# A change to a kernel

A Trainium2 kernel in raw Bass. Each change is traced through the code before it is run; then its result is given, and at the end why.

## The inputs

From the reference program:

~~~python
kernel_name = 'mk_recurrent_d1_jaxref_r4_b70172'
_drawn_inputs = setup_inputs
def setup_inputs(seed: int=0):
    np.random.seed(seed)
    _w = jnp.asarray
    def _L0_attn_setup():
        import jax, jax.numpy as jnp
        import numpy as np
        NUM_HEADS = 16
        key = jax.random.key(seed)
        ks = jax.random.split(key, 11)
        B, S, D = (4, 256, 256)
        M = 128
        hd = D // NUM_HEADS
        s = 0.02
        return {'x': jax.random.normal(ks[0], (B, S, D), jnp.float32), 'Wq': jax.random.normal(ks[1], (D, D), jnp.float32) * s, 'bq': jax.random.normal(ks[2], (D,), jnp.float32) * s, 'Wk': jax.random.normal(ks[3], (D, D), jnp.float32) * s, 'bk': jax.random.normal(ks[4], (D,), jnp.float32) * s, 'Wv': jax.random.normal(ks[5], (D, D), jnp.float32) * s, 'bv': jax.random.normal(ks[6], (D,), jnp.float32) * s, 'Wo': jax.random.normal(ks[7], (D, D), jnp.float32) * s, 'bo': jax.random.normal(ks[8], (D,), jnp.float32) * s, 'rel_k': jax.random.normal(ks[9], (2 * M + 1, hd), jnp.float32), 'rel_v': jax.random.normal(ks[10], (2 * M + 1, hd), jnp.float32)}
    _L0_attn_in = _L0_attn_setup()
    def _L0_ffn_setup():
        import jax, jax.numpy as jnp
        import numpy as np
        D = 256
        H = 1024
        E = 8
        B, N = (2, 512)
        key = jax.random.key(seed)
        ks = jax.random.split(key, 5)
        x = jax.random.normal(ks[0], (B, N, D), dtype=jnp.float32)
        W1 = jax.random.normal(ks[1], (E, D, H), dtype=jnp.float32) / np.sqrt(D)
        W2 = jax.random.normal(ks[2], (E, H, D), dtype=jnp.float32) / np.sqrt(H)
        Wg = jax.random.normal(ks[3], (D, E), dtype=jnp.float32) / np.sqrt(D)
        bg = jax.random.normal(ks[4], (E,), dtype=jnp.float32) * 0.01
        return {'x': x, 'W1': W1, 'W2': W2, 'Wg': Wg, 'bg': bg}
    _L0_ffn_in = _L0_ffn_setup()
    _d = {'L0_attn_x': _L0_attn_in['x'], 'L0_attn_Wq': _L0_attn_in['Wq'], 'L0_attn_bq': _L0_attn_in['bq'], 'L0_attn_Wk': _L0_attn_in['Wk'], 'L0_attn_bk': _L0_attn_in['bk'], 'L0_attn_Wv': _L0_attn_in['Wv'], 'L0_attn_bv': _L0_attn_in['bv'], 'L0_attn_Wo': _L0_attn_in['Wo'], 'L0_attn_bo': _L0_attn_in['bo'], 'L0_attn_rel_k': _L0_attn_in['rel_k'], 'L0_attn_rel_v': _L0_attn_in['rel_v'], 'L0_ffn_W1': _L0_ffn_in['W1'], 'L0_ffn_W2': _L0_ffn_in['W2'], 'L0_ffn_Wg': _L0_ffn_in['Wg'], 'L0_ffn_bg': _L0_ffn_in['bg']}
    _x0 = _d['L0_attn_x']
    _d['L0_attn_x'] = jax.random.normal(jax.random.fold_in(jax.random.key(seed), 1), (2, 2048, 256), dtype=_x0.dtype)
    del _x0
    return _d
def setup_inputs(seed=0):
    import zlib
    import numpy as np
    out = dict(_drawn_inputs(seed))
    spreads = {}
    factors = {'L0_attn_Wq': 4.998,
     'L0_attn_bq': 8.0,
     'L0_attn_Wk': 8.0,
     'L0_attn_bk': 64.0,
     'L0_attn_Wv': 8.0,
     'L0_attn_bv': 25.07,
     'L0_attn_bo': 7.984,
     'L0_attn_rel_k': 4.4,
     'L0_ffn_bg': 7.518}
    for name, (base, spread) in spreads.items():
        noise = np.random.default_rng([zlib.crc32(name.encode()), seed]).standard_normal(out[name].shape)
        drawn = base * np.exp(spread * noise) if base else spread * noise
        out[name] = jnp.asarray(drawn.astype(out[name].dtype))
    for name, factor in factors.items():
        out[name] = (out[name] * factor).astype(out[name].dtype)
    return out
~~~

## The kernel

This version passes the check below. Parts that the changes do not touch are left out, as marked.

~~~python
from contextlib import ExitStack
import concourse.bass as bass
from concourse import mybir
F32 = mybir.dt.float32
BF16 = mybir.dt.bfloat16
I32 = mybir.dt.int32
ALU = mybir.AluOpType
ACT = mybir.ActivationFunctionType
AX_X = mybir.AxisListType.X
P = 128
B, S, D = 2, 2048, 256
HEADS, HD = 16, 16
NBH = HEADS * B
NB = S // P
TILES = B * S // P
DC = D // P
M = 128
NE, FF = 8, 1024
FC = FF // P
XT = TILES + NE - 1
RING = 3
OUT_ROWS = (TILES + RING) * P
EPS = 1e-5
SCALE = HD ** -0.5
LOWEST = -3.0e38
NO_KEY = -1.0e9
TERMS = 3
KTERM = (2, 1, 0, 1, 0, 0)
RUNS = (3, 2, 1)
ROWS = sum(RUNS) * HD
SHIFTS = 6
ALLROWS = ROWS + SHIFTS
BAND = 3 * P
RELS = 2 * M + 1
WIN = 4 * P
NEARW = 2 * M
CH = 4
# ... lines 38 to 44 stand in the diff
    out = []
    for b in blocks:
# ... lines 47 to 51 left out
def wait(eng, sem, value):
    if not (isinstance(value, int) and value <= 0):
        eng.wait_ge(sem, value)
def chain(eng, sem):
    count = [0]
    def link(ins):
        count[0] += 1
# ... lines 59 to 65 stand in the diff
    PAIRS = CHUNKS // 2
    CTOK = CT * P
# ... lines 68 to 70 left out
    with ExitStack() as ctx:
        def sb(name, shape, dt):
            return ctx.enter_context(nc.sbuf_tensor(name, shape, dt))
        def sem(name):
            return ctx.enter_context(nc.semaphore(name))
# ... lines 76 to 92 left out
        rkT = sb("rkT", [HD, RELS], F32)
        rk_terms = sb("rk_terms", [HD, 3, RELS], BF16)
# ... lines 95 to 100 stand in the diff
        rk_in = sem("rk_in")
        rk_link = sem("rk_link")
# ... lines 103 to 120 left out
        vg_evac = sem("vg_evac")
# ... lines 122 to 131 left out
        with nc.Block() as block:
# ... lines 133 to 167 left out
            @block.gpsimd
            def _(pool):
                pool.memset(con["ident"][:, :], 0.0).then_inc(ident_set, 1)
                pool.memset(con["ident_bf"][:, :], 0.0).then_inc(ident_set, 1)
                pool.wait_ge(ident_set, 2)
# ... lines 173 to 178 stand in the diff
                        c0 = pair_i * 2
                        stacks_out(pool, 1, c0, 0)
                        stacks_out(pool, 1, c0 + 1, 1)
                    pool.wait_ge(vg_evac, NB * (b + 1))
                    pool.dma_start(v_pairs[b], v_all[:, :, NB * b:NB * (b + 1), :].rearrange("p h t d -> p h (t d)")).then_inc(v_out, 16)
                pool.wait_ge(v_out, 16 * B)
            @block.vector
            def _(dve):
                v = nc.vector
                def relative_keys():
                    link = chain(dve, rk_link)
# ... lines 190 to 257 left out
                with dve.Fori(1, PAIRS) as pair_i:
                    c0 = pair_i * 2
                    normalise(c0, 0, pair_i * 16)
                    products(c0 - 1, 1)
# ... lines 262 to 267 stand in the diff
                    act.wait_ge(var_ready, part + 1)
                    nc.scalar.activation(std[:, tiles], var[:, tiles], ACT.Sqrt).then_inc(std_ready, 1)
                def turn(c, half):
                    wait(act, vg_mm, c * CT - CT)
                    for k in range(CT):
                        act.wait_ge(tr_mm, c * CT + k + 1)
                        nc.scalar.activation(xT[half][:, :, k * P:(k + 1) * P], tp[k % 2][:, 0:D].rearrange("p (c m) -> p c m", c=DC),
                                             ACT.Copy).then_inc(xT_evac, 1)
# ... lines 276 to 307 left out
            def _(pe):
# ... lines 309 to 324 left out
                def values(c, half):
                    for k in range(CT):
                        wait(pe, vg_evac, c * CT + k - 1)
                        for d in range(DC):
                            mm = nc.tensor.matmul(pv[k % 2][:, 0:D + NE], xT[half][:, d, k * P:(k + 1) * P], wvg[:, d, :],
# ... lines 330 to 337 left out
                with pe.Fori(1, PAIRS) as pair_i:
# ... lines 339 to 342 left out
                    queries_keys(c0, 0)
                    turn(c0 + 1, 1)
# ... lines 345 to 446 stand in the diff
            return ctx.enter_context(nc.sbuf_tensor(name, shape, dt))
        def sem(name):
            return ctx.enter_context(nc.semaphore(name))
        def two(name, shape, dt):
            return [sb(f"{name}{i}", shape, dt) for i in range(2)]
        q_front = two("q_front", [ROWS, S], BF16)
        k_front = two("k_front", [ROWS, S], BF16)
        q_back = two("q_back", [ALLROWS, S], BF16)
# ... lines 455 to 459 left out
        pwin_T = sb("pwin_T", [P, 2, S], F32)
        left_T = sb("left_T", [P, NB, P], F32)
        left_mask = sb("left_mask", [P, P], BF16)
        probs_T = two("probs_T", [P, S], F32)
        v_far = [two(f"v_far{k}", [P, NB, 32], F32) for k in range(2)]
# ... lines 465 to 467 left out
        part = sb("part", [P, NB, 3, CH], F32)
        lm = sb("lm", [P, CH, 3], F32)
# ... lines 470 to 476 stand in the diff
        tok_i = sb("tok_i", [P, TILES, 2], I32)
        outT = pwin_T[:, 0, S - CW:S]
        v_raw = pwin_T[:, 1, S - CW:S - CW + NB * HD].rearrange("p (i d) -> p i d", d=HD)
        ps1 = [ctx.enter_context(nc.psum_tensor(f"ps1_{i}", [P, 512], F32)) for i in range(2)]
        pst = [ctx.enter_context(nc.psum_tensor(f"pst{i}", [P, 512], F32)) for i in range(2)]
        pout = ctx.enter_context(nc.psum_tensor("pout", [P, 512], F32))
        prel = ctx.enter_context(nc.psum_tensor("prel", [P, 512], F32))
# ... lines 484 to 490 stand in the diff
        qf_in = [sem(f"qf_in{i}") for i in range(2)]
        kf_in = [sem(f"kf_in{i}") for i in range(2)]
        back_in = [sem(f"back_in{i}") for i in range(2)]
        v_in = sem("v_in")
        v_built = sem("v_built")
        s1_mm = sem("s1_mm")
        s1_used = sem("s1_used")
        r_mm = sem("r_mm")
        r_evac = sem("r_evac")
# ... lines 500 to 507 left out
        rows_tp = sem("rows_tp")
        rows_copied = sem("rows_copied")
# ... lines 510 to 517 left out
        winT_mm = sem("winT_mm")
        winT_evac = sem("winT_evac")
        left_ready = sem("left_ready")
        near_pv = sem("near_pv")
        all_pv = sem("all_pv")
        out_evac = sem("out_evac")
        back_mm = sem("back_mm")
# ... lines 525 to 531 left out
        class Step:
            def __init__(self, hb, off):
                self.dn, self.s = divmod(off, NB)
                self.hb = hb
                self.par = self.dn % 2
                self.head = hb + self.dn // 2
                self.n = hb * 2 + self.dn
                self.r, self.g = divmod(self.s, CH)
                self.valid = not isinstance(hb, int) or 0 <= self.n < NBH
            def count(self, per, more):
                return self.sum(2 * per, self.dn * per + more)
            def count2(self, per, more):
                return self.sum(per, self.dn // 2 * per + more)
            def sum(self, per, more):
                return self.hb * per + more if more else (self.hb - 1) * per + per
# ... lines 547 to 554 left out
        def pieces(j, g, gap_right, gap_left):
            blocks = range(CH * g, CH * g + CH)
            sel = dict(right=[i for i in blocks if i <= j - gap_right], left=[i for i in blocks if i >= j + gap_left])
            return [(kind, (at[0] - CH * g) * P, (at[-1] + 1 - CH * g) * P) for kind, at in sel.items() if at]
        def far_pieces(j, g):
            return pieces(j, g, 2, 2)
        def all_pieces(j, g):
            return pieces(j, g, 0, 1)
# ... lines 563 to 569 stand in the diff
                def step(hb, off):
                    if at_start(hb) and off == 1 - NB:
                        sp.dma_start(rv_ends[:, 0, :], io["rel_v"][0, :].partition_broadcast(P)).then_inc(const_in, 16)
                        sp.dma_start(rv_ends[:, 1, :], io["rel_v"][2 * M, :].partition_broadcast(P)).then_inc(const_in, 16)
                        sp.wait_ge(const_set, 1)
                        sp.dma_start(rv_win[:, 0, 0:HD], io["rel_v"][0:M, :]).then_inc(const_in, 16)
                        sp.dma_start(rv_win[:, 1, 0:HD], io["rel_v"][M:2 * M, :]).then_inc(const_in, 16)
                        sp.wait_ge(const_set, CONSTS + 3)
# ... lines 578 to 635 left out
                def load_stack(stack, t, of_keys, x, loaded):
                    row = 0
                    for n in RUNS:
                        first = (TERMS - n) * HD if of_keys else 0
# ... lines 640 to 647 left out
            @block.gpsimd
            def _(pool):
                pool.memset(rv_win[:, :, :], 0.0).then_inc(const_set, 1)
                pool.memset(zero[:, :, :], 0.0).then_inc(const_set, 1)
# ... lines 652 to 657 stand in the diff
                    for v in (v_far[0][p], v_far[1][p]):
                        pool.memset(v[:, :, HD:HD + 1], 1.0)
                        pool.memset(v[:, :, HD + 1:32], 0.0).then_inc(const_set, 1)
                pool.memset(left_mask[:, :], 1.0).then_inc(const_set, 1)
                pool.memset(rv_left[:, :], 0.0).then_inc(const_set, 1)
                pool.wait_ge(const_set, CONSTS)
                pool.affine_select(out=left_mask[:, :], in_=left_mask[:, :], compare_op=ALU.is_gt, fill=0.0, base=0,
                                   pattern=[[1, P]], channel_multiplier=-1).then_inc(const_set, 1)
                pool.wait_ge(const_in, 16 * 4)
                nc.gpsimd.tensor_tensor(rv_left[:, 0:HD], rv_ends[:, 0, :], rv_ends[:, 1, :], ALU.subtract).then_inc(const_set, 1)
                nc.gpsimd.tensor_tensor(rv_win[:, :, 0:HD], rv_win[:, :, 0:HD], rv_ends[:, :, :], ALU.subtract).then_inc(const_set, 1)
# ... lines 669 to 672 left out
                def step(hb, off):
                    w = Step(hb, off - LAG_T - 1)
                    if w.valid:
# ... lines 676 to 679 left out
                        nc.gpsimd.tensor_tensor(left_T[:, w.s, :], own, left_mask[:, :], ALU.mult).then_inc(left_ready, 1)
                    y = Step(hb, off - 4)
                    if off % CH == 0 and y.valid:
# ... lines 683 to 689 stand in the diff
                                                rmax[y.par][:, four].unsqueeze(2).to_broadcast([P, CH, 2]), ALU.subtract).then_inc(shift_link, 1)
                        pool.wait_ge(shift_link, k + 1)
                        copied(t[:, :, :, 0], sh[:, :, :]).then_inc(shift_link, 1)
                        pool.wait_ge(shift_link, k + 2)
                        nc.gpsimd.tensor_tensor(sh[:, :, :], sh[:, :, :], t[:, :, :, 0], ALU.subtract).then_inc(shift_link, 1)
# ... lines 695 to 697 left out
                        nc.gpsimd.tensor_tensor(sh[:, :, :], sh[:, :, :], t[:, :, :, 1], ALU.subtract).then_inc(shift_link, 1)
# ... lines 699 to 736 left out
            def _(pe):
                def step(hb, off):
                    a = Step(hb, off)
                    t = Step(hb, off - LAG_T)
                    x = Step(hb, off + LAG_R)
                    w = Step(hb, off - LAG_T - 1)
                    y = Step(hb, off - 6)
                    o = Step(hb, off - LAG_O)
                    ended = Step(hb, off - LAG_T - 2)
# ... lines 746 to 759 stand in the diff
                        mm.then_inc(back_mm, 1)
                    def weighted(g, c0, c1, values, probs, first=False):
                        return nc.tensor.matmul(pout[32 * g:32 * g + 32, c0:c1], values, probs, start=first, stop=False, skip_group_check=True)
                    def left_values():
                        for g in range(CH):
                            mm = weighted(g, 0, CW, rv_left[:, :], left_T[:, CH * g:CH * g + CH, :].rearrange("p i c -> p (i c)"))
                        return mm
                    def near_values(b):
                        for g in range(CH):
                            mm = weighted(g, 0, CW, rv_win[:, b, :], pwin_T[:, b, g * CW:(g + 1) * CW])
                        return mm
                    def turn_band_and_window():
# ... lines 772 to 774 left out
                        for i in bl:
                            b = t.s - i + 1
                            mm = nc.tensor.transpose(pband[:, (i - t.s + 1) * P:(i - t.s + 2) * P], band[t.par][:, i, b * P:(b + 1) * P], con["ident"][:, :])
                        mm.then_inc(bandT_mm, 1)
# ... lines 779 to 786 stand in the diff
                    def key_values():
                        if w.s == 0:
                            pe.wait_ge(v_built, w.count(1, 1))
# ... lines 790 to 792 left out
                        values = dict(right=v_far[1][w.par], left=v_far[0][w.par])
                        for nth in range(2):
                            for g in range(CH):
                                ps = all_pieces(w.s, g)
                                if nth < len(ps):
                                    kind, c0, c1 = ps[nth]
                                    mm = weighted(g, c0, c1, values[kind][:, w.s, :], probs_T[w.s % 2][:, g * CW + c0:g * CW + c1],
                                                  first=(w.s == 0 and nth == 0))
# ... lines 801 to 807 left out
                    for u in range(CH):
# ... lines 809 to 815 left out
                        if t.valid:
# ... lines 817 to 819 left out
                            for kind, c0, c1 in far_pieces(t.s, u):
                                k = dict(right=k_right, left=k_left)[kind][t.par]
                                mm = nc.tensor.matmul(pst[u % 2][:, c0:c1], k[:, t.s * P:(t.s + 1) * P], q_back[t.par][:, u * CW + c0:u * CW + c1],
                                                      start=True, stop=True)
                            mm.then_inc(st_mm, 1)
                        if u == 0 and ended.s == NB - 1 and ended.valid:
                            pe.wait_ge(left_ready, ended.count(16, 16))
                            left_values().then_inc(all_pv, 1)
                        if u == 1 and x.valid:
                            if x.s == 0:
                                pe.wait_ge(qf_in[x.par], x.count2(48, 48))
# ... lines 831 to 844 stand in the diff
                            turn_back()
                loop(step)
            @block.vector
            def _(dve):
                for p in range(2):
                    nc.vector.memset(k_left[p][ROWS:ALLROWS, :], 0.0).then_inc(shift_set, 1)
                    nc.vector.memset(k_right[p][ROWS:ALLROWS, :], 1.0).then_inc(shift_set, 1)
                dve.wait_ge(shift_set, 4)
                for p in range(2):
                    nc.vector.memset(k_left[p][ROWS:ROWS + 3, :], 1.0).then_inc(shift_set, 1)
                    nc.vector.memset(k_right[p][ROWS:ROWS + 3, :], 0.0).then_inc(shift_set, 1)
                dve.wait_ge(const_set, CONSTS + 3)
                def step(hb, off):
# ... lines 858 to 863 stand in the diff
                        dve.wait_ge(s1_used, last.count(64, 16 * last.r + 16))
                        nc.vector.tensor_reduce(lm[:, :, :], part[:, four, :, :], AX_X, ALU.max).then_inc(max_link, 1)
                    def add_relative():
                        dve.wait_ge(max_link, links + 1)
                        dve.wait_ge(ends_done, last.count(4, last.r + 1))
                        nc.vector.tensor_tensor(lm[:, :, :], lm[:, :, :], rel_ends[last.par][:, four, :], ALU.add).then_inc(max_link, 1)
                    def row_maxima():
                        dve.wait_ge(max_link, links + 2)
                        wait(dve, shift_ready, last.count(4, last.r + 1 - 8))
# ... lines 873 to 878 stand in the diff
                        if a.valid:
                            dve.wait_ge(s1_mm, a.count(64, 4 * a.s + u + 1))
                            blocks = range(CH * u, CH * u + CH)
                            parts = [(0, [j for j in blocks if j <= i - 2]), (1, [j for j in blocks if j >= i + 2]),
                                     (2, [j for j in blocks if abs(j - i) <= 1])]
                            for kind, sel in [(kind, sel) for kind, sel in parts if sel]:
                                src = ps1[u % 2][:, (sel[0] - CH * u) * P:(sel[-1] + 1 - CH * u) * P]
                                peak = part[:, a.s, kind, u:u + 1]
                                if kind == 2:
                                    b = sel[0] - i + 1
                                    dst = band[a.par][:, a.s, b * P:(b + len(sel)) * P]
                                    ins = nc.vector.tensor_tensor_reduce(dst, src, dst, 1.0, LOWEST, ALU.add, ALU.max, peak)
                                else:
                                    ins = nc.vector.tensor_reduce(peak, src, AX_X, ALU.max)
# ... lines 893 to 898 stand in the diff
                        rv = rden[:, :].rearrange("p (r g) -> p r g", r=CH)
                        dve.wait_ge(back_mm, o.count(1, 1))
                        nc.vector.reciprocal(rv, back[:, :, :, HD]).then_inc(den_ready, 1)
                        dve.wait_ge(den_ready, o.count(1, 1))
                        dst = attn[:, o.n, :, :].rearrange("p (g r) d -> p r g d", g=CH)
                        nc.vector.tensor_tensor(dst, back[:, :, :, 0:HD], rv.unsqueeze(3).to_broadcast([P, CH, CH, HD]), ALU.mult).then_inc(norm_done, 1)
                loop(step)
            @block.scalar
            def _(act):
                def step(hb, off):
                    ended = Step(hb, off - LAG_T - 2)
# ... lines 910 to 916 stand in the diff
                    def near_keys():
                        c0, c1 = near_columns(t.s)
                        b0 = (t.s - 1) * P
# ... lines 920 to 933 stand in the diff
                        if x.g == 0:
                            before = Step(hb, off + LAG_R - 8)
# ... lines 936 to 944 stand in the diff
                    for u in range(CH):
                        if t.valid:
                            act.wait_ge(st_mm, t.count(64, 4 * t.s + u + 1))
                            for _, c0, c1 in far_pieces(t.s, u):
                                ins = nc.scalar.activation(probs_T[t.s % 2][:, u * CW + c0:u * CW + c1], pst[u % 2][:, c0:c1], ACT.Exp, scale=SCALE)
# ... lines 950 to 962 stand in the diff
    with ExitStack() as ctx:
        def sb(name, shape, dt):
            return ctx.enter_context(nc.sbuf_tensor(name, shape, dt))
        def sem(name):
            return ctx.enter_context(nc.semaphore(name))
        def two(name, shape, dt):
            return [sb(f"{name}{i}", shape, dt) for i in range(2)]
# ... lines 970 to 984 left out
        px = ctx.enter_context(nc.psum_tensor("px", [P, 512], F32))
        ph = [ctx.enter_context(nc.psum_tensor(f"ph{i}", [P, 512], F32)) for i in range(2)]
        pt = [ctx.enter_context(nc.psum_tensor(f"pt{i}", [P, 512], F32)) for i in range(2)]
        py = ctx.enter_context(nc.psum_tensor("py", [P, 512], F32))
# ... lines 989 to 1022 left out
            def _(sp):
                sp.dma_start(wo[:, :, :], io["woT"].rearrange("(c p) n -> p c n", p=P)).then_inc(wo_in, 16)
                sp.dma_start(bo[:, :], io["bo"].partition_broadcast(P)).then_inc(wo_in, 16)
                for e in range(NE):
                    sp.dma_start(w1[:, e], io["w1"][e].rearrange("(c p) f -> p c f", p=P)).then_inc(w1_in, 16)
                for e in range(NE):
                    sp.dma_start(w2[:, e], io["w2"][e].rearrange("(c p) d -> p c d", p=P)).then_inc(w2_in, 16)
            @block.gpsimd
            def _(pool):
                def fetch_x(T):
                    if T < XT:
                        wait(pool, x_tp, T - RING + 1)
                        pool.indirect_dma_start(out=xs[T % RING][:, :], out_offset=None, in_=dram["xn"][:, :],
                                                in_offset=rows_of(dram["xn"], T, 1)).then_inc(xs_in[T % RING], 16)
                def fetch_x_s(T):
                    if T < XT:
                        wait(pool, out_done[T % RING], landed(T) - 16)
                        pool.indirect_dma_start(out=xg[T % RING][:, :, :].rearrange("p k d -> p (k d)"), out_offset=None,
                                                in_=dram["x_s"].rearrange("t k d -> t (k d)"),
                                                in_offset=rows_of(dram["x_s"], T, 1)).then_inc(xg_in[T % RING], 16)
                def put(T):
                    pool.wait_ge(res_ready, T + 1)
                    pool.indirect_dma_start(out=out[:, :], out_offset=rows_of(out, T, 0), in_=xg[T % RING][:, 0, :],
                                            in_offset=None).then_inc(out_done[T % RING], 16)
                for T in range(RING):
                    fetch_x(T)
                s_tab = dram["x_s"].rearrange("(t p) k d -> p t k d", p=P)
                for g in range(TILES // SG):
                    pool.wait_ge(s_ready, SG * (g + 1))
                    pool.dma_start(s_tab[:, SG * g:SG * (g + 1), 1, :], s_rows[g % 2][:, :, :]).then_inc(s_out[g % 2], 16)
                for i in range(2):
                    pool.wait_ge(s_out[i], 16 * (TILES // SG // 2))
                for T in range(RING - 1):
                    fetch_x_s(T)
                for T in range(XT):
                    fetch_x(T + RING)
                    fetch_x_s(T + RING - 1)
                    put(T)
                for i in range(RING):
                    pool.wait_ge(out_done[i], 16 * (XT // RING))
# ... lines 1063 to 1131 left out
            def _(act):
                def turn_attn(t, h):
                    wait(act, o_mm, t - 1)
                    act.wait_ge(a_tp, t + 1)
                    nc.scalar.activation(aT[h][:, :, :], pa[h][:, 0:D].rearrange("p (c m) -> p c m", c=DC), ACT.Copy).then_inc(a_evac, 1)
                for t in range(TILES):
                    turn_attn(t, t % 2)
                def hidden(T):
                    for half in range(2):
                        act.wait_ge(h_mm, T * 2 + half + 1)
                        wait(act, h_tp, T * 2 + half - 3)
                        nc.scalar.activation(hid[T % 2][:, half * 512:(half + 1) * 512], ph[half][:, :], ACT.Gelu_apprx_tanh).then_inc(gelu_done, 1)
                def tanh(T):
                    act.wait_ge(y_mm, T + 1)
                    wait(act, res_ready, T - 1)
                    nc.scalar.activation(gate[T % 2][:, :], py[:, 0:D], ACT.Tanh, scale=0.5).then_inc(tanh_done, 1)
                for T in range(XT):
                    hidden(T)
                    if T > 0:
                        tanh(T - 1)
                tanh(XT - 1)
# ... lines 1153 to 1198 left out
def build(nc, io, out):
    def scratch(name, shape, dt):
        return nc.dram_tensor(name, shape, dt, kind="Internal").ap()
    dram = dict(
# ... lines 1203 to 1211 left out
    with ExitStack() as ctx:
        def sb(name, shape, dt):
            return ctx.enter_context(nc.sbuf_tensor(name, shape, dt))
        con = dict(ident=sb("ident", [P, P], F32), ident_bf=sb("ident_bf", [P, P], BF16), rel_k=sb("rel_k", [ROWS, RELS], BF16))
        pos_i = sb("pos_i", [P, TILES], I32)
# ... lines 1217 to 1224 stand in the diff
        experts(nc, io, dram, con, attn, expert_i, slots, out)
_INS = ["x", "wqT", "wkT", "wvT", "wg", "bq", "bk", "bv", "bg", "rel_kT", "rel_v", "woT", "bo", "w1", "w2"]
# ... lines 1227 to 1240 left out
    arrays, io = {}, {}
# ... lines 1242 to 1244 left out
        io[name] = nc.dram_tensor(f"in_{name}_dram", arr.shape, _mybir.dt.from_np(arr.dtype), kind="ExternalInput").ap()
# ... lines 1246 to 1249 left out
~~~

## The check

Each version is built for the chip and then run in the instruction-level simulator with its race detector on. The run must end, and the outputs must be finite and agree with the reference within bounds. A version can fail by a data race, a semaphore race, a deadlock, NaN or inf, wrong values, a read of memory that it has not written, or a refusal by the build. The simulator fills memory that was never written with NaN and refuses most reads of bytes that still belong to an earlier tile.

## Change 1, to the kernel above

~~~diff
--- before.py
+++ after.py
@@ -38,7 +38,7 @@
 CW = S // CH
 LAG_R = 14
 LAG_T = 18
-LAG_O = LAG_T + 5
+LAG_O = LAG_T + 6
 def band_blocks(i):
     return [j for j in (i - 1, i, i + 1) if 0 <= j < NB]
 def runs(blocks):
@@ -59,7 +59,7 @@
         ins.then_inc(sem, 1)
         eng.wait_ge(sem, count[0])
     return link
-def project(nc, io, dram, con, lg_all):
+def project(nc, io, dram, con, lg_all, pos_i, expert_i):
     CT = 4
     CHUNKS = TILES // CT
     QT = 2 * CT
@@ -95,6 +95,33 @@
         tp = [ctx.enter_context(nc.psum_tensor(f"tp{i}", [P, 512], F32)) for i in range(2)]
         pq = [ctx.enter_context(nc.psum_tensor(f"pq{i}", [P, 512], F32)) for i in range(2)]
         pv = [ctx.enter_context(nc.psum_tensor(f"pv{i}", [P, 512], F32)) for i in range(2)]
+        iota_i = sb("iota_i", [P, XT], I32)
+        iota_f = sb("iota_f", [P, XT], F32)
+        iota_e = sb("iota_e", [P, NE], F32)
+        iota_c = sb("iota_c", [P, TILES], F32)
+        before = sb("before", [P, P], BF16)
+        ones = sb("ones", [P, P], BF16)
+        top = sb("top", [P, TILES], F32)
+        eq = sb("eq", [P, TILES, NE], F32)
+        pick = sb("pick", [P, TILES], F32)
+        oh = sb("oh", [P, TILES, NE], BF16)
+        tot = sb("tot", [P, TILES, NE], F32)
+        cum = [sb(f"cum{i}", [P, TILES, NE], F32) for i in range(2)]
+        base = sb("base", [P, TILES, NE], F32)
+        more = sb("more", [P, NE, TILES], F32)
+        nt = sb("nt", [P, NE], F32)
+        end = [sb(f"end{i}", [P, NE], F32) for i in range(2)]
+        first = sb("first", [P, NE], F32)
+        posf = sb("posf", [P, TILES], F32)
+        past = sb("past", [P, XT, NE], F32)
+        expf = sb("expf", [P, XT], F32)
+        pr = ctx.enter_context(nc.psum_tensor("pr", [P, 2, TILES * NE], F32))
+        iota_set = sem("iota_set")
+        tri_set = sem("tri_set")
+        link_sem = sem("route_link")
+        oh_ready = sem("oh_ready")
+        counts_mm = sem("counts_mm")
+        pos_ready = sem("pos_ready")
         x_first = sem("x_first")
         x_rest = sem("x_rest")
         w_in = sem("w_in")
@@ -173,6 +200,12 @@
                 for m in (con["ident"], con["ident_bf"]):
                     pool.affine_select(out=m[:, :], in_=m[:, :], compare_op=ALU.not_equal, fill=1.0, base=0,
                                        pattern=[[-1, P]], channel_multiplier=1).then_inc(ident_set, 1)
+                pool.iota(iota_i[:, :], pattern=[[1, XT]], base=0, channel_multiplier=0).then_inc(iota_set, 1)
+                pool.memset(ones[:, :], 1.0).then_inc(tri_set, 1)
+                pool.memset(before[:, :], 1.0).then_inc(tri_set, 1)
+                pool.wait_ge(tri_set, 2)
+                pool.affine_select(out=before[:, :], in_=before[:, :], compare_op=ALU.is_gt, fill=0.0, base=0,
+                                   pattern=[[1, P]], channel_multiplier=-1).then_inc(tri_set, 1)
                 v_pairs = dram["v"].rearrange("(h b) p i d -> b p h (i d)", b=B)
                 for b in range(B):
                     with pool.Fori(b * (PAIRS // B), (b + 1) * (PAIRS // B)) as pair_i:
@@ -262,6 +295,51 @@
                     normalise(c0 + 1, 1, pair_i * 16)
                     products(c0, 0)
                 products(CHUNKS - 1, 1)
+                link = chain(dve, link_sem)
+                dve.wait_ge(vg_evac, TILES)
+                def over(ap, shape, axis):
+                    return ap.unsqueeze(axis).to_broadcast(shape)
+                TE = [P, TILES, NE]
+                dve.wait_ge(iota_set, 1)
+                link(v.tensor_copy(iota_f[:, :], iota_i[:, :]))
+                v.tensor_scalar(iota_e[:, :], iota_f[:, 0:NE], -float(NE), None, ALU.add)
+                v.tensor_scalar(iota_c[:, :], iota_f[:, 0:TILES], float(P), None, ALU.mult)
+                link(v.tensor_reduce(top[:, :], lg_all[:, :, :], AX_X, ALU.max))
+                link(v.tensor_tensor(eq[:, :, :], lg_all[:, :, :], over(top[:, :], TE, 2), ALU.is_ge))
+                link(v.tensor_tensor(eq[:, :, :], eq[:, :, :], over(iota_e[:, :], TE, 1), ALU.mult))
+                link(v.tensor_reduce(pick[:, :], eq[:, :, :], AX_X, ALU.min))
+                v.tensor_tensor(oh[:, :, :], over(iota_e[:, :], TE, 1), over(pick[:, :], TE, 2), ALU.is_equal).then_inc(oh_ready, 1)
+                dve.wait_ge(counts_mm, 1)
+                v.tensor_copy(cum[0][:, :, :], pr[:, 1, :].rearrange("p (t e) -> p t e", e=NE))
+                link(v.tensor_copy(tot[:, :, :], pr[:, 1, :].rearrange("p (t e) -> p t e", e=NE)))
+                a = 0
+                k = 1
+                while k < TILES:
+                    v.tensor_copy(cum[1 - a][:, 0:k, :], cum[a][:, 0:k, :])
+                    link(v.tensor_tensor(cum[1 - a][:, k:, :], cum[a][:, k:, :], cum[a][:, 0:TILES - k, :], ALU.add))
+                    a, k = 1 - a, 2 * k
+                ET = [P, NE, TILES]
+                link(v.tensor_tensor(more[:, :, :], over(cum[a][:, TILES - 1, :], ET, 2), over(iota_c[:, :], ET, 1), ALU.is_gt))
+                link(v.tensor_reduce(nt[:, :], more[:, :, :], AX_X, ALU.add))
+                link(v.tensor_copy(end[0][:, :], nt[:, :]))
+                b, k = 0, 1
+                while k < NE:
+                    v.tensor_copy(end[1 - b][:, 0:k], end[b][:, 0:k])
+                    link(v.tensor_tensor(end[1 - b][:, k:], end[b][:, k:], end[b][:, 0:NE - k], ALU.add))
+                    b, k = 1 - b, 2 * k
+                link(v.tensor_tensor(first[:, :], end[b][:, :], nt[:, :], ALU.subtract))
+                link(v.tensor_scalar(first[:, :], first[:, :], float(P), None, ALU.mult))
+                link(v.tensor_tensor(base[:, :, :], cum[a][:, :, :], tot[:, :, :], ALU.subtract))
+                link(v.tensor_tensor(base[:, :, :], base[:, :, :], pr[:, 0, :].rearrange("p (t e) -> p t e", e=NE), ALU.add))
+                link(v.tensor_tensor(base[:, :, :], base[:, :, :], over(first[:, :], TE, 1), ALU.add))
+                link(v.tensor_tensor(base[:, :, :], base[:, :, :], oh[:, :, :], ALU.mult))
+                link(v.tensor_reduce(posf[:, :], base[:, :, :], AX_X, ALU.add))
+                v.tensor_copy(pos_i[:, :], posf[:, :]).then_inc(pos_ready, 1)
+                XE = [P, XT, NE]
+                link(v.tensor_tensor(past[:, :, :], over(iota_f[:, :], XE, 2), over(end[b][:, :], XE, 1), ALU.is_ge))
+                link(v.tensor_reduce(expf[:, :], past[:, :, :], AX_X, ALU.add))
+                link(v.tensor_scalar(expf[:, :], expf[:, :], float(NE - 1), None, ALU.min))
+                v.tensor_copy(expert_i[:, :], expf[:, :]).then_inc(pos_ready, 1)
             @block.scalar
             def _(act):
                 def root(part, tiles):
@@ -345,102 +423,11 @@
                     values(c0, 0)
                 queries_keys(CHUNKS - 1, 1)
                 values(CHUNKS - 1, 1)
-def route(nc, lg_all, pos_i, expert_i):
-    with ExitStack() as ctx:
-        def sb(name, shape, dt):
-            return ctx.enter_context(nc.sbuf_tensor(name, shape, dt))
-        def sem(name):
-            return ctx.enter_context(nc.semaphore(name))
-        iota_i = sb("iota_i", [P, XT], I32)
-        iota_f = sb("iota_f", [P, XT], F32)
-        iota_e = sb("iota_e", [P, NE], F32)
-        iota_c = sb("iota_c", [P, TILES], F32)
-        before = sb("before", [P, P], BF16)
-        ones = sb("ones", [P, P], BF16)
-        top = sb("top", [P, TILES], F32)
-        eq = sb("eq", [P, TILES, NE], F32)
-        pick = sb("pick", [P, TILES], F32)
-        oh = sb("oh", [P, TILES, NE], BF16)
-        tot = sb("tot", [P, TILES, NE], F32)
-        cum = [sb(f"cum{i}", [P, TILES, NE], F32) for i in range(2)]
-        base = sb("base", [P, TILES, NE], F32)
-        more = sb("more", [P, NE, TILES], F32)
-        nt = sb("nt", [P, NE], F32)
-        end = [sb(f"end{i}", [P, NE], F32) for i in range(2)]
-        first = sb("first", [P, NE], F32)
-        posf = sb("posf", [P, TILES], F32)
-        past = sb("past", [P, XT, NE], F32)
-        expf = sb("expf", [P, XT], F32)
-        pr = ctx.enter_context(nc.psum_tensor("pr", [P, 2, TILES * NE], F32))
-        iota_set = sem("iota_set")
-        tri_set = sem("tri_set")
-        link_sem = sem("route_link")
-        oh_ready = sem("oh_ready")
-        counts_mm = sem("counts_mm")
-        pos_ready = sem("pos_ready")
-        with nc.Block() as block:
-            @block.gpsimd
-            def _(pool):
-                pool.iota(iota_i[:, :], pattern=[[1, XT]], base=0, channel_multiplier=0).then_inc(iota_set, 1)
-                pool.memset(ones[:, :], 1.0).then_inc(tri_set, 1)
-                pool.memset(before[:, :], 1.0).then_inc(tri_set, 1)
-                pool.wait_ge(tri_set, 2)
-                pool.affine_select(out=before[:, :], in_=before[:, :], compare_op=ALU.is_gt, fill=0.0, base=0,
-                                   pattern=[[1, P]], channel_multiplier=-1).then_inc(tri_set, 1)
-            @block.tensor
-            def _(pe):
                 pe.wait_ge(tri_set, 3)
                 pe.wait_ge(oh_ready, 1)
                 ohv = oh[:, :, :].rearrange("p t e -> p (t e)")
                 nc.tensor.matmul(pr[:, 0, :], before[:, :], ohv, start=True, stop=True)
                 nc.tensor.matmul(pr[:, 1, :], ones[:, :], ohv, start=True, stop=True).then_inc(counts_mm, 1)
-            @block.vector
-            def _(dve):
-                link = chain(dve, link_sem)
-                v = nc.vector
-                def over(ap, shape, axis):
-                    return ap.unsqueeze(axis).to_broadcast(shape)
-                TE = [P, TILES, NE]
-                dve.wait_ge(iota_set, 1)
-                link(v.tensor_copy(iota_f[:, :], iota_i[:, :]))
-                v.tensor_scalar(iota_e[:, :], iota_f[:, 0:NE], -float(NE), None, ALU.add)
-                v.tensor_scalar(iota_c[:, :], iota_f[:, 0:TILES], float(P), None, ALU.mult)
-                link(v.tensor_reduce(top[:, :], lg_all[:, :, :], AX_X, ALU.max))
-                link(v.tensor_tensor(eq[:, :, :], lg_all[:, :, :], over(top[:, :], TE, 2), ALU.is_ge))
-                link(v.tensor_tensor(eq[:, :, :], eq[:, :, :], over(iota_e[:, :], TE, 1), ALU.mult))
-                link(v.tensor_reduce(pick[:, :], eq[:, :, :], AX_X, ALU.min))
-                v.tensor_tensor(oh[:, :, :], over(iota_e[:, :], TE, 1), over(pick[:, :], TE, 2), ALU.is_equal).then_inc(oh_ready, 1)
-                dve.wait_ge(counts_mm, 1)
-                v.tensor_copy(cum[0][:, :, :], pr[:, 1, :].rearrange("p (t e) -> p t e", e=NE))
-                link(v.tensor_copy(tot[:, :, :], pr[:, 1, :].rearrange("p (t e) -> p t e", e=NE)))
-                a = 0
-                k = 1
-                while k < TILES:
-                    v.tensor_copy(cum[1 - a][:, 0:k, :], cum[a][:, 0:k, :])
-                    link(v.tensor_tensor(cum[1 - a][:, k:, :], cum[a][:, k:, :], cum[a][:, 0:TILES - k, :], ALU.add))
-                    a, k = 1 - a, 2 * k
-                ET = [P, NE, TILES]
-                link(v.tensor_tensor(more[:, :, :], over(cum[a][:, TILES - 1, :], ET, 2), over(iota_c[:, :], ET, 1), ALU.is_gt))
-                link(v.tensor_reduce(nt[:, :], more[:, :, :], AX_X, ALU.add))
-                link(v.tensor_copy(end[0][:, :], nt[:, :]))
-                b, k = 0, 1
-                while k < NE:
-                    v.tensor_copy(end[1 - b][:, 0:k], end[b][:, 0:k])
-                    link(v.tensor_tensor(end[1 - b][:, k:], end[b][:, k:], end[b][:, 0:NE - k], ALU.add))
-                    b, k = 1 - b, 2 * k
-                link(v.tensor_tensor(first[:, :], end[b][:, :], nt[:, :], ALU.subtract))
-                link(v.tensor_scalar(first[:, :], first[:, :], float(P), None, ALU.mult))
-                link(v.tensor_tensor(base[:, :, :], cum[a][:, :, :], tot[:, :, :], ALU.subtract))
-                link(v.tensor_tensor(base[:, :, :], base[:, :, :], pr[:, 0, :].rearrange("p (t e) -> p t e", e=NE), ALU.add))
-                link(v.tensor_tensor(base[:, :, :], base[:, :, :], over(first[:, :], TE, 1), ALU.add))
-                link(v.tensor_tensor(base[:, :, :], base[:, :, :], oh[:, :, :], ALU.mult))
-                link(v.tensor_reduce(posf[:, :], base[:, :, :], AX_X, ALU.add))
-                v.tensor_copy(pos_i[:, :], posf[:, :]).then_inc(pos_ready, 1)
-                XE = [P, XT, NE]
-                link(v.tensor_tensor(past[:, :, :], over(iota_f[:, :], XE, 2), over(end[b][:, :], XE, 1), ALU.is_ge))
-                link(v.tensor_reduce(expf[:, :], past[:, :, :], AX_X, ALU.add))
-                link(v.tensor_scalar(expf[:, :], expf[:, :], float(NE - 1), None, ALU.min))
-                v.tensor_copy(expert_i[:, :], expf[:, :]).then_inc(pos_ready, 1)
 def attend(nc, io, dram, con, pos_i, slots, attn):
     with ExitStack() as ctx:
         def sb(name, shape, dt):
@@ -470,7 +457,7 @@
         rmax = two("rmax", [P, NB], F32)
         rel_ends = two("rel_ends", [P, NB, 3], F32)
         sh = sb("sh", [P, CH, 2], F32)
-        shb = two("shb", [P, CH, SHIFTS], BF16)
+        shb = two("shb", [P, CH, 32], BF16)
         rden = sb("rden", [P, NB], F32)
         zero = sb("zero", [P, CH, 2], F32)
         empty = sb("empty", [P, XT, 2], I32)
@@ -484,7 +471,8 @@
         pband = ctx.enter_context(nc.psum_tensor("pband", [P, 512], F32))
         psmall = ctx.enter_context(nc.psum_tensor("psmall", [P, 512], F32))
         pnear = psmall[:, 0:NEARW]
-        prow = psmall[0:SHIFTS, NEARW:512].bitcast(BF16)
+        ROW_AT = 320
+        prow = prel[:, ROW_AT:ROW_AT + P // 2].bitcast(BF16)
         const_in = sem("const_in")
         const_set = sem("const_set")
         shift_set = sem("shift_set")
@@ -563,7 +551,7 @@
         def near_columns(j):
             bl = band_blocks(j)
             return bl[0] * P, (bl[-1] + 1) * P
-        CONSTS = 17
+        CONSTS = 19
         with nc.Block() as block:
             @block.sync
             def _(sp):
@@ -652,6 +640,7 @@
                 pool.memset(part[:, :, :, :], LOWEST).then_inc(const_set, 1)
                 for p in range(2):
                     pool.memset(rel_ends[p][:, :, :], 0.0).then_inc(const_set, 1)
+                    pool.memset(shb[p][:, :, :], 0.0).then_inc(const_set, 1)
                     pool.memset(rel[p][:, :, 0:1], 0.0).then_inc(const_set, 1)
                     pool.memset(band[p][:, 0, 0:P], NO_KEY).then_inc(const_set, 1)
                     pool.memset(band[p][:, NB - 1, BAND - P:BAND], NO_KEY).then_inc(const_set, 1)
@@ -683,7 +672,7 @@
                         g = y.count(4, y.r)
                         k = y.count(20, 5 * y.r)
                         four = slice(4 * y.r, 4 * y.r + 4)
-                        t = shb[y.r % 2][:, :, :].rearrange("p g (k t) -> p g k t", k=2)
+                        t = shb[y.r % 2][:, :, 0:SHIFTS].rearrange("p g (k t) -> p g k t", k=2)
                         pool.wait_ge(rmax_ready, g + 1)
                         wait(pool, rows_tp, y.count(4, y.r - 1))
                         nc.gpsimd.tensor_tensor(sh[:, :, :], rel_ends[y.par][:, four, 0:2],
@@ -746,14 +735,13 @@
                     def shift_rows():
                         pe.wait_ge(shift_ready, y.count(4, y.r + 1))
                         wait(pe, rows_copied, y.count(4, y.r))
-                        if w.valid:
-                            wait(pe, winT_evac, w.count(16, w.s + 1))
-                        for g in range(CH):
-                            mm = nc.tensor.transpose(prow[0:SHIFTS, g * P:(g + 1) * P], shb[y.r % 2][:, g, :], con["ident_bf"][:, :])
-                        mm.then_inc(rows_tp, 1)
+                        if not x.valid:
+                            pe.wait_ge(r_evac, NBH * 16)
+                        nc.tensor.transpose(prow, shb[y.r % 2][:, :, :].rearrange("p g k -> p (g k)"), con["ident_bf"][:, :]).then_inc(rows_tp, 1)
                     def turn_back():
                         pe.wait_ge(out_evac, o.count(1, 1))
                         wait(pe, norm_done, o.count(1, 0))
+                        pe.wait_ge(rows_copied, y.count(4, y.r + 1) if y.valid else NBH * 4)
                         wait(pe, r_evac, x.count(16, x.s + 1) if x.valid else NBH * 16)
                         for r in range(CH):
                             mm = nc.tensor.transpose(prel[:, r * P:(r + 1) * P], pwin_T[:, 0, S - CW + r * P:S - CW + (r + 1) * P], con["ident"][:, :])
@@ -779,8 +767,6 @@
                         if t.g == 0:
                             pe.wait_ge(win_in[t.r % 2], t.count(32, 16 * (t.r // 2 + 1)))
                         wait(pe, winT_evac, t.count(16, t.s))
-                        if off % CH == 2 and y.valid:
-                            pe.wait_ge(rows_copied, y.count(4, y.r + 1))
                         for b in range(2):
                             mm = nc.tensor.transpose(pnear[:, b * P:(b + 1) * P], pwin[t.r % 2][:, t.g, b * P:(b + 1) * P], con["ident"][:, :])
                         mm.then_inc(winT_mm, 1)
@@ -831,14 +817,18 @@
                             wait(pe, r_evac, x.count(16, x.s))
                             if t.s == LAG_O - LAG_T:
                                 wait(pe, norm_done, t.count(1, 0))
+                            if off % CH == 2 and y.valid:
+                                shift_rows()
+                            if off % CH == 3 and y.valid:
+                                pe.wait_ge(rows_copied, y.count(4, y.r + 1))
                             nc.tensor.matmul(prel[:, 0:RELS], q_front[x.par][:, x.s * P:(x.s + 1) * P], con["rel_k"][:, :], start=True, stop=True).then_inc(r_mm, 1)
-                        if u == 1 and off % CH == 2 and y.valid:
+                        if u == 1 and off % CH == 2 and y.valid and not x.valid:
                             shift_rows()
                         if u == (2 if w.s == 0 else 1) and w.valid:
                             key_values()
-                        if u in (0, 2) and w.s == NB - 1 and w.valid:
+                        if u >= 2 and w.s == NB - 1 and w.valid:
                             pe.wait_ge(winT_evac, w.count(16, 16))
-                            near_values(u // 2).then_inc(near_pv, 1)
+                            near_values(u - 2).then_inc(near_pv, 1)
                         if u == 2 and t.valid:
                             turn_band_and_window()
                         if u == 2 and o.s == NB - 1 and o.valid:
@@ -858,6 +848,8 @@
                     a = Step(hb, off)
                     i = a.s
                     last = Step(hb, off - 1)
+                    shifted = Step(hb, off - 6)
+                    x = Step(hb, off + LAG_R)
                     four = slice(4 * last.r, 4 * last.r + 4)
                     links = last.count(8, 2 * last.r)
                     def piece_maxima():
@@ -873,6 +865,13 @@
                         wait(dve, band_ready, last.count(16, 4 * last.r + 4 - 32))
                         nc.vector.tensor_reduce(rmax[last.par][:, four], lm[:, :, :], AX_X, ALU.max).then_inc(rmax_ready, 1)
                     maxima = (piece_maxima, add_relative, row_maxima)
+                    def shift_rows():
+                        dve.wait_ge(rows_tp, shifted.count(4, shifted.r + 1))
+                        dve.wait_ge(r_evac, x.count(16, x.s + 1) if x.valid else NBH * 16)
+                        for g in range(CH):
+                            i = CH * shifted.r + g
+                            ins = nc.vector.tensor_copy(q_back[shifted.par][ROWS:ALLROWS, i * P:(i + 1) * P], prow[32 * g:32 * g + SHIFTS, :])
+                        ins.then_inc(rows_copied, 1)
                     for u in range(CH):
                         if a.valid and a.g == 0 and u == 0:
                             dve.wait_ge(rel_in[a.par][a.r], a.count2(32 if a.r in (0, 3) else 16, 32 if a.r in (0, 3) else 16))
@@ -893,6 +892,8 @@
                             ins.then_inc(s1_used, 1)
                         if last.valid and last.g == CH - 1 and u < 3:
                             maxima[u]()
+                        if u == 1 and off % CH == 2 and shifted.valid:
+                            shift_rows()
                     o = Step(hb, off - LAG_O)
                     if o.s == NB - 1 and o.valid:
                         back = prel[:, :].rearrange("p (r g d) -> p r g d", r=CH, g=CH)
@@ -910,7 +911,7 @@
                     x = Step(hb, off + LAG_R)
                     t = Step(hb, off - LAG_T)
                     y = Step(hb, off - 5)
-                    shifted = Step(hb, off - 6)
+                    w = Step(hb, off - LAG_T - 1)
                     def finished():
                         act.wait_ge(all_pv, ended.count(1, 1))
                         nc.scalar.activation(outT, pout[:, :], ACT.Copy).then_inc(out_evac, 1)
@@ -920,14 +921,14 @@
                         act.wait_ge(bandT_mm, t.count(16, t.s + 1))
                         nc.scalar.activation(probs_T[t.s % 2][:, c0:c1], pband[:, c0 - b0:c1 - b0], ACT.Exp, scale=SCALE).then_inc(bandT_evac, 1)
                     def window():
-                        act.wait_ge(winT_mm, t.count(16, t.s + 1))
-                        if t.s == 0:
-                            wait(act, near_pv, t.count(2, 0))
-                        if t.s == NB - CH:
-                            wait(act, back_mm, t.count(1, 0))
-                            if Step(hb, off - LAG_T + NB).valid:
-                                act.wait_ge(v_built, t.count(1, 2))
-                        nc.scalar.activation(pwin_T[:, :, t.s * P:(t.s + 1) * P], pnear.rearrange("p (b c) -> p b c", b=2),
+                        act.wait_ge(winT_mm, w.count(16, w.s + 1))
+                        if w.s == 0:
+                            wait(act, near_pv, w.count(2, 0))
+                        if w.s == NB - CH:
+                            wait(act, back_mm, w.count(1, 0))
+                            if Step(hb, off - LAG_T - 1 + NB).valid:
+                                act.wait_ge(v_built, w.count(1, 2))
+                        nc.scalar.activation(pwin_T[:, :, w.s * P:(w.s + 1) * P], pnear.rearrange("p (b c) -> p b c", b=2),
                                              ACT.Exp, scale=SCALE).then_inc(winT_evac, 1)
                     def relative():
                         act.wait_ge(r_mm, x.count(16, x.s + 1))
@@ -936,9 +937,6 @@
                             wait(act, rel_out[before.r], before.count(16, 16) if before.valid else 0)
                             wait(act, ends_done, x.count(4, x.r - 1))
                         nc.scalar.activation(rel[x.r % 2][:, x.g, M:M + RELS], prel[:, 0:RELS], ACT.Copy).then_inc(r_evac, 1)
-                    def shift_rows():
-                        act.wait_ge(rows_tp, shifted.count(4, shifted.r + 1))
-                        nc.scalar.activation(q_back[shifted.par][ROWS:ALLROWS, shifted.r * CW:(shifted.r + 1) * CW], prow, ACT.Copy).then_inc(rows_copied, 1)
                     if t.valid:
                         wait(act, pv_done, t.count(16, t.s - 1))
                         wait(act, left_ready, t.count(16, t.s - 1))
@@ -950,13 +948,12 @@
                             ins.then_inc(exp_done, 1)
                         if u == 2 and t.valid:
                             near_keys()
-                            window()
                         if u == 0 and ended.s == NB - 1 and ended.valid:
                             finished()
                         if u == 1 and x.valid:
                             relative()
-                        if u == 1 and off % CH == 2 and shifted.valid:
-                            shift_rows()
+                        if u == 1 and w.valid:
+                            window()
                 loop(step)
 def experts(nc, io, dram, con, attn, expert_i, slots, out):
     SG = 4
@@ -1217,8 +1214,7 @@
         expert_i = sb("expert_i", [P, XT], I32)
         with ExitStack() as early:
             lg_all = early.enter_context(nc.sbuf_tensor("lg_all", [P, TILES, NE], F32))
-            project(nc, io, dram, con, lg_all)
-            route(nc, lg_all, pos_i, expert_i)
+            project(nc, io, dram, con, lg_all, pos_i, expert_i)
         attn = sb("attn", [P, NBH, NB, HD], F32)
         slots = sb("slots", [P, XT, 2], I32)
         attend(nc, io, dram, con, pos_i, slots, attn)
~~~

### Trace

Step 1. Hunks in order.
- `LAG_O` 23 to 24.
- `project` gains `pos_i, expert_i`; route's buffers, PSUM `pr` and six semaphores move into it.
- Pool gets the iota and triangle work, DVE the routing chain, PE the two count matmuls; `route` goes.
- `shb` becomes `[P, CH, 32]`; `prow` moves from `psmall` to `prel` columns 320..383; `CONSTS` 17 to 19, with two new `shb` memsets.
- PE: one shift transpose instead of four; a new wait in `turn_back`; the `rows_copied` wait leaves the window transpose; `near_values` moves to u = 2 and 3.
- DVE takes `shift_rows` from ACT, as four copies.
- ACT: `window` runs on `w` (one step later) at u = 1.
- `build` drops the `route` call.

Step 2. Routing inside `project`: does each read have a writer before it? `lg_all` is read after `dve.wait_ge(vg_evac, TILES)`, all 32 evacuations; its writer is in left-out lines, but Pool already takes `NB * (b + 1)` as values ready. `iota_i` is ordered by `iota_set`, `before` and `ones` by `tri_set` 3, `oh` by `oh_ready`, `pr` by `counts_mm`. The chain starts at its own semaphore with count 0 and stands after the Fori loops, so its values are constants. No cycle: Pool sets the triangles before its v loop, and PE reaches the count matmuls after its last `values`.

Step 3. Space there. `pr` is 2·256·4 = 2048 bytes, one bank; with `tp`, `pq`, `pv` the printed lines give seven of eight. Other allocations sit in left-out lines. SBUF growth is about 10 KiB; the total cannot be formed.

Step 4. Shape of the new shift path. `prel[:, 320:384].bitcast(BF16)` is [128, 128]. `shb` flattened is [128, 4·32], so its transpose puts row k of block g at partition 32g + k. DVE copies `prow[32 * g:32 * g + SHIFTS, :]` to q_back partitions 96..101, columns `i * P` with i = 4r + g. That is the old target `r * CW` split in four. Starts 0, 32, 64, 96 and 96 are quadrant starts; there is one input, so the two-SBUF-input hazard is absent. PSUM is only read as bf16, which the Trainium skill allows at element alignment, and the transpose fills even aligned pairs. Columns 6..31 of `shb` are zero from the memsets: two increments, CONSTS + 2. Pool waits for `CONSTS` before use. The inner `i` in `shift_rows` is local and leaves the outer one alone.

Step 5. Does `prel` now collide? The Trainium skill says two engines in one bank and quadrant collide whatever the columns. Take off = 10: y.s = 4, r = 1, x.s = 8. PE waits `r_evac` for x.s = 8 (ACT finished the previous read), transposes, then runs the relative matmul. ACT reads after `r_mm`. DVE waits `rows_tp` and `r_evac` x.s + 1 = 9, so it follows both the matmul and ACT's read. At off = 11, `off % CH == 3`, y.s = 5 keeps r = 1, and PE waits `rows_copied` r + 1 before the next matmul; ACT's read follows that matmul. `start=True` on the relative matmul clears bits and not data, so prow's values survive until DVE's copy. Closed by the off % 4 == 3 wait.

Step 6. `turn_back` at o.s = 15: off ≡ 15 + 24 ≡ 7. Here y.s = 1, r = 0, whose transpose ran at off 6; the new `rows_copied` wait covers it, and `r_evac` covers off 7's relative read. DVE reads at the end of step 7. The next write is at off 8, where t.s = (8 − 18) mod 16 = 6 = `LAG_O - LAG_T`, with value t.count(1, 0) = 2hb − 1, against o.n + 1 = 2hb − 2 + 1. Equal.

Step 7. The tail, with x invalid: is a shift transpose ordered after DVE's normalising read? For head 31 (a.s = 0 at off 16, hb 15), x ends at off 17, shifts come at 22, 26, 30, 34, and head 29 turns back at 23. At 22 PE waits `r_evac` NBH·16, and at 23 `turn_back` waits for rows r = 0. At 26 nothing names `norm_done`. However, `shift_ready` for r = 1 comes from Pool after `rmax_ready`, which DVE raises at step 24, u = 2, behind the normalising multiply of step 23. VectorE's queue is strict FIFO, and that maximum also waits on its predecessors' `max_link`, issued after the multiply. So PE follows the read. At off 39 y is past the end, and NBH·4 = 128 copies is the right total.

Step 8. Could PE's earlier shift wait make a cycle? PE step 10 u = 1 needs Pool's step 8 shift, which needs DVE step 8 u = 2, which needs PE step 8 scores. DVE step 10 u = 1 needs ACT's step 10 relative, which needs PE u = 1 and things of step 9. Later in the same PE step nothing feeds those. The last group r = 3 is copied at off 18, where t.s = 0 begins; PE's wait for it is in lines 817 to 819, not printed, but the copy is issued at u = 1 as before and needs nothing from PE after u = 1.

Step 9. `window` on `w`. PE's `winT_mm` for w came at step off − 1, u = 2; ACT reads at u = 1; PE rewrites `pnear` at u = 2 after `winT_evac` t.count(16, t.s), which is exactly w's evacuation. ACT's u = 1 does not need PE's u = 2, so no cycle. `psmall` now holds only `pnear`, so dropping the `rows_copied` wait there leaves no unordered access.

Step 10. Users of `pwin_T`. At w.s = 15 PE waits winT_evac 16 at u = 2 and runs `near_values(0)`, then (1) at u = 3; indices u − 2 are 0 and 1, two increments per head. w.s = 0 overwrites after near_pv 2n. `finished` writes outT after `all_pv`, which PE raises after both near groups. At w.s = 12 (off 15), `back_mm` n was raised at off 7, and `v_built` w.count(1, 2) guards `v_raw`, with the valid test shifted by the same one step. Had near_values stayed at u = 0 it would have met a later window; moving it avoids that wait in front of relative work.

Step 11. WAR on q_back: DVE's copy follows `rows_tp`; PE issued the reads of head n − 2 before that transpose, and matmuls complete in order. `shb` reuse still waits `rows_tp` r − 1 on Pool. Nothing is left open here.

Step 12. The loop bounds in lines 547 to 554 must cover one more step for `LAG_O`; they are not printed. The riskiest new access is DVE's read of `prow` in the bank shared with the relative scores; `dve.wait_ge(r_evac, ...)` and PE's `rows_copied` wait at off % 4 == 3 close it. No printed line shows a fault, and a pass is forecast; the remaining doubt is a bank race in the tail or space in `project`.

Verdict before the run: it passes the check (chance of passing: 80 in 100).

### Result

The version passed the check. It also gave the right result on a Trainium2 chip.

## Why change 1 passed

A near version failed with a data race:

~~~text
PsumBankConflict: PSUM bank conflict (core 0): DVE READ(prel) and the earlier PE WRITE(prel) both use PSUM bank 5, partitions 0-31, and nothing orders them: the earlier instruction is PE instruction #242 and engine DVE is only synchronized with PE instructions through #241.
Prior Instruction I-9042 :  PE Matmult out=[dt.float32@prel_set:[[512, 128], [1, 257]]] in=[dt.bfloat16@rel_k_set:[[257, 96], [1, 257]], dt.bfloat16@q_front1_set+512:[[2048, 96], [1, 128]]] start_tensor_calc=True stop_tensor_calc=True tile_size=(128, 128) tile_position=(0, 0)  update:S[r_mm]++1
[cut]
~~~

From that version to this one:

~~~diff
--- before.py
+++ after.py
@@ -850,4 +850,5 @@
                     last = Step(hb, off - 1)
                     shifted = Step(hb, off - 6)
+                    x = Step(hb, off + LAG_R)
                     four = slice(4 * last.r, 4 * last.r + 4)
                     links = last.count(8, 2 * last.r)
@@ -867,4 +868,5 @@
                     def shift_rows():
                         dve.wait_ge(rows_tp, shifted.count(4, shifted.r + 1))
+                        dve.wait_ge(r_evac, x.count(16, x.s + 1) if x.valid else NBH * 16)
                         for g in range(CH):
                             i = CH * shifted.r + g
~~~

Moving `prow` into `prel` puts two things in one bank: the shift rows, which DVE copies out, and the relative scores, which PE writes and ACT reads. At u = 1 of an `off % CH == 2` step PE transposes the rows (raising `rows_tp`) and then at once issues the `prel[:, 0:RELS]` matmul. `rows_tp` alone therefore orders DVE behind the transpose only.

The near version stops there. Its message has DVE's read of `prel` against the earlier PE matmul #242, output 257 columns wide, with DVE synchronized only through #241, likely the shift transpose. The columns are disjoint (0..256 against 320..383), but the rule, stated by the PSUM skill page and enforced by the message, goes by bank and partitions, not address.

The deciding line is `dve.wait_ge(r_evac, x.count(16, x.s + 1) if x.valid else NBH * 16)`. ACT raises `r_evac` after its own read, which follows `r_mm`, so DVE comes after both the matmul and ACT's read. On the other side, PE's `rows_copied` wait at `off % CH == 3` holds the next matmul until DVE has copied. `start=True` clears bits, not data, so the rows survive the matmul between.

The trace in hindsight. The forecast was right. Step 5 decided it: at off = 10 it takes x.s = 8, PE waits `r_evac` for 8 and DVE for 9, which recounts correctly, and step 12 names this same wait as the riskiest point. The `norm_done` count in step 6 (2hb − 1 on both sides) and the tail offsets 22, 26, 30, 34 and 23 in step 7 also recount. Step 3 could not form the SBUF total, step 8 leaned on unprinted lines 817 to 819 and step 12 on lines 547 to 554; the passing run settles those doubts about space, the wait and the loop bounds for this build.

To carry over. When a small result moves into a PSUM bank that another engine's matmul also writes, check that its reader waits for every access issued to that bank since the producer, disjoint columns included, and that the next writer waits for the reader.
